# A change to a kernel

A Trainium2 kernel in raw Bass. Each change is traced through the code before it is run; then its result is given, and at the end why.

## The inputs

From the reference program:

~~~python
kernel_name = 'mk_prb_d1_jaxref_r4_e9b5a7'
_drawn_inputs = setup_inputs
def setup_inputs(seed: int=0):
    np.random.seed(seed)
    _w = jnp.asarray
    def _L0_attn_setup():
        import jax, jax.numpy as jnp
        import numpy as np
        D_MODEL = 256
        N_HEAD = 16
        SEQ = 512
        BATCH = 2
        key = jax.random.key(seed)
        x = jax.random.normal(key, (BATCH, SEQ, D_MODEL), dtype=jnp.float32)
        return {'x': x}
    _L0_attn_in = _L0_attn_setup()
    def _L0_ffn_setup():
        import jax, jax.numpy as jnp
        import numpy as np
        LORA_DIM = 16
        LORA_TOKEN_INDEX = 1
        B, S, D, H = (4, 512, 256, 1024)
        key = jax.random.key(seed)
        ks = jax.random.split(key, 6)
        x = jax.random.normal(ks[0], (B, S, D), dtype=jnp.float32)
        W1 = jax.random.normal(ks[1], (H, D), dtype=jnp.float32) * 0.02
        b1 = jnp.zeros((H,), dtype=jnp.float32)
        W2 = jax.random.normal(ks[2], (D, H), dtype=jnp.float32) * 0.02
        b2 = jnp.zeros((D,), dtype=jnp.float32)
        scale = jnp.asarray(0.001, dtype=jnp.float32)
        return {'x': x, 'W1': W1, 'b1': b1, 'W2': W2, 'b2': b2, 'scale': scale}
    _L0_ffn_in = _L0_ffn_setup()
    _d = {'L0_attn_x': _L0_attn_in['x'], 'L0_ffn_W1': _L0_ffn_in['W1'], 'L0_ffn_b1': _L0_ffn_in['b1'], 'L0_ffn_W2': _L0_ffn_in['W2'], 'L0_ffn_b2': _L0_ffn_in['b2'], 'L0_ffn_scale': _L0_ffn_in['scale']}
    _x0 = _d['L0_attn_x']
    _d['L0_attn_x'] = jax.random.normal(jax.random.fold_in(jax.random.key(seed), 1), (8, 1024, 256), dtype=_x0.dtype)
    del _x0
    return _d
def setup_inputs(seed=0):
    import zlib
    import numpy as np
    out = dict(_drawn_inputs(seed))
    spreads = {'L0_ffn_b1': (0.0, 0.313), 'L0_ffn_b2': (0.0, 0.1)}
    factors = {}
    for name, (base, spread) in spreads.items():
        noise = np.random.default_rng([zlib.crc32(name.encode()), seed]).standard_normal(out[name].shape)
        drawn = base * np.exp(spread * noise) if base else spread * noise
        out[name] = jnp.asarray(drawn.astype(out[name].dtype))
    for name, factor in factors.items():
        out[name] = (out[name] * factor).astype(out[name].dtype)
    return out
~~~

## The kernel

This version passes the check below.

~~~python
from contextlib import ExitStack
import concourse.bass as bass
from concourse import mybir
FP32 = mybir.dt.float32
FP32R = mybir.dt.float32r
FP16 = mybir.dt.float16
I32 = mybir.dt.int32
ALU = mybir.AluOpType
ACT = mybir.ActivationFunctionType
B, S, D, HID = 8, 1024, 256, 1024
P = 128
HEADS, HD = 16, 16
NT = S // P
DT = D // P
MT = HID // P
BANK = 512
GH = 4
GROUPS = HEADS // GH
VW = 32
QSCALE = 1024.0
EXP_SCALE = HD ** -0.5 / QSCALE ** 2
EPS = 1e-5
CHUNK = 512
TB = CHUNK // P
NLORA = 4
HEAD_ROWS = 4 * HD
SLOTS = [
    [(0, 0, 512)],
    [(1, 128, 384), (3, 384, 128)],
    [(0, 512, 512)],
    [(2, 256, 256), (6, 768, 256)],
    [(1, 512, 512)],
    [(4, 512, 512)],
    [(2, 512, 512)],
    [(5, 640, 384), (7, 896, 128)],
    [(3, 512, 512)],
]
NS = len(SLOTS)
HALF_DONE = (3, NS - 1)
SEQ = NS * GROUPS
ALL = B * SEQ
RING = 3
assert all(sum(n for _, _, n in segs) == BANK for segs in SLOTS)
assert sum(n for segs in SLOTS for _, _, n in segs) == sum(S - P * kb for kb in range(NT))
def columns(i):
    at = 0
    for kb, q0, n in SLOTS[i]:
        yield kb, q0, n, at, q0 == kb * P
        at += n
DIAG = [sum(c[4] for c in columns(i)) for i in range(NS)]
def masks_before(slot):
    return 2 * (slot // NS * sum(DIAG) + sum(DIAG[:slot % NS]))
PAIRS = SEQ // 2
BEHIND = {
    0: [("ffn1", 0, 0, 1)],
    1: [("ffn1", 0, 1, 2)],
    2: [("ffn1", 0, 2, MT)],
    3: [("ffn2", 0, 0, 8)],
    4: [("ffn2", 0, 8, 16)],
    5: [("ffn2", 0, 16, 24)],
    6: [("ffn2", 0, 24, 32)],
    7: [("ffn2", 0, 32, 40)],
    8: [("ffn2", 0, 40, 48)],
    9: [("ffn1", 1, 0, 1)],
    10: [("ffn1", 1, 1, 2)],
    11: [("ffn1", 1, 2, MT)],
    12: [("ffn2", 1, 0, 8)],
    13: [("ffn2", 1, 8, 16)],
    14: [("ffn2", 1, 16, 24)],
    15: [("ffn2", 1, 24, 32)],
    16: [("ffn2", 1, 32, 40)],
    17: [("ffn2", 1, 40, 48)],
}
FIRST_AHEAD = [("ffn1", 0, 0, 1)]
FIRST_BEHIND = {
    **BEHIND,
    0: [("ffn1", 0, 1, MT)],
    1: [("ffn2", 0, 0, 6)],
    2: [("ffn2", 0, 6, 12)],
    3: [("ffn2", 0, 12, 18)],
    4: [("ffn2", 0, 18, 24)],
    5: [("ffn2", 0, 24, 30)],
    6: [("ffn2", 0, 30, 36)],
    7: [("ffn2", 0, 36, 42)],
    8: [("ffn2", 0, 42, 48)],
}
def bursts(b):
    return (2, 11) if b else (0, 11)
HALF_PASSES = 3 * MT
FFN2_PASSES = DT * HALF_PASSES
HROWS = P // 2
LN_STATS, LN_RSTD, LN_APPLY, TURN_XN, SPLIT_PAIR, ADD_B2 = 2, 3, (3, 4), (4, 6), (10, 10), (7, 7)
SCALE_ODD, ADD_M1, SPLIT_XT, SPLIT_M1, ADD_M2, COPY_V, SPLIT_M2 = 9, 9, 11, 13, 15, 16, (17, 0)
FIRST_B2 = 4
PIECES = 4
XT_USES = 4
EARLY = (4, 4)
GELUS = 4
def early_before(b, c):
    return sum(EARLY) * b + sum(EARLY[:c])
def ahead(b, p):
    return FIRST_AHEAD if (b, p) == (0, 0) else ()
def behind(b, p):
    return (BEHIND if b else FIRST_BEHIND).get(p, ())
def heads_of(g):
    return slice(2 * GH * (g // 2) + g % 2, 2 * GH * (g // 2 + 1), 2)
def _uses():
    had, end = [0, 0], {}
    for b in range(B):
        for p in range(PAIRS):
            for what, c, first, until in (*ahead(b, p), *behind(b, p)):
                if what == "ffn1":
                    for m in range(first, until):
                        end[what, b, c, m] = m % 2, had[m % 2], len(end)
                        had[m % 2] += 1
                elif until == FFN2_PASSES:
                    end[what, b, c] = None, tuple(had), len(end)
                    had = [n + 1 for n in had]
    return end
USE = _uses()
assert len(USE) == B * (2 * MT + 2)
STACK_DMAS = 2 + GH
STORE_DMAS = 3
QUARTERS = P // VW
OUT_DMAS = QUARTERS * DT * 2
def attention_ffn(nc, x, w1t, w2t, b1, b2, scale, out):
    ctx = ExitStack()
    with ctx:
        def sb(name, shape, dt=FP32):
            return ctx.enter_context(nc.sbuf_tensor(name, shape, dt))
        def pb(name, shape):
            return ctx.enter_context(nc.psum_tensor(name, shape, FP32))
        def sem(name):
            return ctx.enter_context(nc.semaphore(name))
        k_dram = nc.dram_tensor("k_dram", [B, HEADS, HD, 2, S], FP16, kind="Internal").ap()
        q_dram = nc.dram_tensor("q_dram", [B, HEADS, HD, 2, 2, S], FP16, kind="Internal").ap()
        xt_dram = nc.dram_tensor("xt_dram", [B, 2, P, NT // 2, DT, QUARTERS, VW], FP32, kind="Internal").ap()
        even_dram = nc.dram_tensor("even_dram", [B, 2 * NLORA, D], FP32, kind="Internal").ap()
        q_stack = sb("q_stack", [P, 2, 2, S], FP16)
        k_stack = sb("k_stack", [P, 2, 2, S], FP16)
        probs = sb("probs", [P, RING, GH, BANK])
        v_ones = sb("v_ones", [P, NT, HEADS, VW])
        xn = sb("xn", [P, NT, D])
        xt_w2 = sb("xt_w2", [P, DT * S])
        xt = xt_w2[:, :].rearrange("p (t s) -> p t s", t=DT)
        w2 = xt_w2[:, :].rearrange("p (t o) -> p t o", t=MT)
        w1 = sb("w1", [P, DT, HID])
        xt_hi = sb("xt_hi", [P, DT, S], FP32R)
        xt_lo = sb("xt_lo", [P, DT, S], FP32R)
        xt_pair = sb("xt_pair", [P, 2, DT, S], FP16)
        w1_hi = sb("w1_hi", [P, DT, HID], FP32R)
        w1_lo = sb("w1_lo", [P, DT, HID], FP32R)
        w2_hi = sb("w2_hi", [P, MT, D], FP32R)
        w2_lo = sb("w2_lo", [P, MT, D], FP32R)
        xn_turned = sb("xn_turned", [P, NT // 2, DT, QUARTERS, VW])
        gelu = sb("gelu", [P, GELUS, CHUNK])
        g_hi = sb("g_hi", [P, MT, CHUNK], FP32R)
        g_lo = sb("g_lo", [P, MT, CHUNK], FP32R)
        even = sb("even", [P, 2 * NLORA, D])
        odd = sb("odd", [P, DT, 2 * NLORA])
        acc = sb("acc", [P, 2, DT, S // VW, VW])
        o_sb = sb("o_sb", [P, BANK])
        rden = sb("rden", [P, BANK // VW, 1])
        stats = sb("stats", [P, NT, 6])
        mean_var = sb("mean_var", [P, NT, 2])
        var_eps = sb("var_eps", [P, NT, 1])
        rstd = sb("rstd", [P, NT, 1])
        newton = sb("newton", [P, NT, 1])
        ident = xn_turned[:, 0, 0, :, :].rearrange("p k r -> p (k r)")
        b1_sb = sb("b1_sb", [P, MT])
        b2_sb = sb("b2_sb", [P, DT, VW])
        scale_sb = sb("scale_sb", [P, 1])
        scores = pb("scores", [P, 2, 2 * BANK])
        o_ps = pb("o_ps", [P, 2, BANK])
        work = pb("work", [P, 2, BANK])
        consts_in, b1_in = sem("consts_in"), sem("b1_in")
        ident_zero, ident_made, v_ones_made = sem("ident_zero"), sem("ident_made"), sem("v_ones_made")
        x_in = [sem(f"x_in{i}") for i in range(4)]
        acc_in = [sem("acc_in0"), sem("acc_in1")]
        w1_in, w2_in = sem("w1_in"), sem("w2_in")
        turned, turned_out = sem("turned"), sem("turned_out")
        xt_in = [sem("xt_in0"), sem("xt_in1")]
        stacks_in = [sem("stacks_in0"), sem("stacks_in1")]
        even_out, even_in, out_stored = sem("even_out"), sem("even_in"), sem("out_stored")
        xn_half_ready = sem("xn_half_ready")
        first_t, first_hi, first_lo = sem("first_t"), sem("first_hi"), sem("first_lo")
        first_xt_hi, first_xt_lo = sem("first_xt_hi"), sem("first_xt_lo")
        first_w1 = sem("first_w1")
        first_rows, first_even = sem("first_rows"), sem("first_even")
        first_stacks = sem("first_stacks")
        sel_zero, sel_made, spread = sem("sel_zero"), sem("sel_made"), sem("spread")
        pair_out = [sem(f"pair_out{t}") for t in range(DT)]
        scores_ready, exp_done, masked, pv_done = sem("scores_ready"), sem("exp_done"), sem("masked"), sem("pv_done")
        o_evac = [sem("o_evac0"), sem("o_evac1")]
        work_ready = sem("work_ready")
        work_free = [sem("work_free0"), sem("work_free1")]
        g_split, m2_added, gelu_early = sem("g_split"), sem("m2_added"), sem("gelu_early")
        w1_ready, w2_ready = sem("w1_ready"), sem("w2_ready")
        xn_ready, pair_ready, xt_split, v_ready = sem("xn_ready"), sem("pair_ready"), sem("xt_split"), sem("v_ready")
        o_added, ffn_added, w2_half_free = sem("o_added"), sem("ffn_added"), sem("w2_half_free")
        chain = sem("chain")
        block = ctx.enter_context(nc.Block())
        sel = q_stack[:, 1, :, :].rearrange("p u s -> p (u s)")[:, 0:8 * P].rearrange("p (k u a m) -> p k u a m", k=2, u=2, a=2)
        first_bank = [work[:, 0, :], work[:, 1, :], o_ps[:, 0, :], o_ps[:, 1, :]]
        def x_quarter(eng, b, i):
            blocks = slice(NT // 4 * i, NT // 4 * (i + 1))
            eng.dma_start(xn[:, blocks, :], x[b, :, :].rearrange("(t p) d -> p t d", p=P)[:, blocks, :])\
               .then_inc(x_in[i], 16)
        def acc_quarter(eng, b, j):
            eng.dma_start(acc[VW * j:VW * (j + 1), b % 2, :, :, :],
                          x[b, :, :].rearrange("(a r) (t j c) -> j r t a c", r=VW, t=DT, j=QUARTERS)[j]).then_inc(acc_in[b % 2], 16)
        def out_quarter(eng, b, half, t, j):
            rows = slice(BANK // VW * half, BANK // VW * (half + 1))
            eng.dma_start(out[b, :, :].rearrange("(a r) (t j c) -> j r t a c", r=VW, t=DT, j=QUARTERS)[j, :, t, rows, :],
                          acc[VW * j:VW * (j + 1), b % 2, t, rows, :]).then_inc(out_stored, 16)
        def q_part(eng, b, t, part):
            heads = slice(HEADS // DT * t, HEADS // DT * (t + 1))
            eng.dma_start(q_dram[b, heads, :, :, part, :].rearrange("h c a s -> (h c) a s"),
                          xt_pair[:, part, t, :].unsqueeze(1).broadcast_to([P, 2, S])).then_inc(pair_out[t], 16)
        def stacks_half(eng, b, g, h, tok=slice(0, S)):
            rows = slice(HEAD_ROWS * h, HEAD_ROWS * (h + 1))
            n = tok.stop - tok.start
            eng.dma_start(q_stack[rows, g % 2, :, tok],
                          q_dram[b, heads_of(g), :, :, :, tok].rearrange("(u h) c a e s -> h (c a e) u s", h=2)[h])\
               .then_inc(stacks_in[g % 2], 16)
            for u in range(GH // 2):
                eng.dma_start(k_stack[rows, g % 2, u, tok],
                              k_dram[b, heads_of(g), :, :, tok].rearrange("(u h) c a s -> u h (c a) s", h=2)[u, h]
                              .unsqueeze(1).broadcast_to([2 * HD, 2, n])).then_inc(stacks_in[g % 2], 16)
        @block.sync
        def _(sp):
            def load_x(b):
                for i in range(4):
                    x_quarter(sp, b, i)
            def load_acc(b):
                for j in range(QUARTERS):
                    acc_quarter(sp, b, j)
            def store_acc(b, half, t):
                sp.wait_ge(o_added, 2 * (GROUPS * b + 2 * t + 1) + half + 1)
                sp.wait_ge(ffn_added, 2 * DT * b + DT * half + t + 1)
                for j in range(QUARTERS // 2 if (b, half, t) == (B - 1, 1, 1) else QUARTERS):
                    out_quarter(sp, b, half, t, j)
            def load_w1():
                sp.dma_start(w1[:, :, :], w1t.rearrange("(t p) h -> p t h", p=P)).then_inc(w1_in, 16)
            def load_w2():
                sp.dma_start(w2, w2t.rearrange("(t p) o -> p t o", p=P)).then_inc(w2_in, 16)
            def store_even(b):
                sp.dma_start(even_dram[b, :, :], xn[1:1 + 4 * NLORA:2, 0, :]).then_inc(even_out, 16)
            def load_even(b):
                sp.wait_ge(even_out, 16 * b)
                sp.dma_start(even[:, :, :], even_dram[b, :, :].partition_broadcast(P)).then_inc(even_in, 16)
            def store_k(b, t):
                heads = slice(HEADS // DT * t, HEADS // DT * (t + 1))
                sp.wait_ge(pair_ready, DT * b + t + 1)
                sp.dma_start(k_dram[b, heads, :, :, :].rearrange("h c a s -> (h c) a s"),
                             xt_pair[:, :, t, :]).then_inc(pair_out[t], 16)
            def store_heads(b, t):
                store_k(b, t)
                for part in range(2):
                    q_part(sp, b, t, part)
            def load_stacks(b, g):
                sp.wait_ge(pair_out[g // 2], 16 * STORE_DMAS * (b + 1))
                for h in range(2):
                    stacks_half(sp, b, g, h)
            def store_turned(b, half):
                sp.wait_ge(turned, 2 * (b - 1) + half + 1)
                sp.dma_start(xt_dram[b, half, :, :, :, :, :].rearrange("p n t k r -> p (n t k r)"),
                             xn_turned[:, :, :, :, :].rearrange("p n t k r -> p (n t k r)")).then_inc(turned_out, 16)
            def load_xt(b, half):
                sp.wait_ge(turned_out, 16 * (2 * (b - 1) + half + 1))
                for t in range(DT):
                    for k in range(QUARTERS):
                        sp.dma_start(xt[VW * k:VW * (k + 1), t, BANK * half:BANK * (half + 1)],
                                     xt_dram[b, half, :, :, t, k, :].rearrange("(i c) n r -> c n i r", i=QUARTERS))\
                          .then_inc(xt_in[half], 16)
            def scored(slots):
                sp.wait_ge(scores_ready, 2 * slots)
            x_quarter(sp, 0, 0)
            x_quarter(sp, 0, 2)
            load_w1()
            load_w2()
            store_k(0, 0)
            q_part(sp, 0, 0, 0)
            sp.wait_ge(pair_out[0], 16 * STORE_DMAS)
            for h in range(2):
                stacks_half(sp, 0, 0, h, slice(BANK, S))
            store_heads(0, 1)
            sp.wait_ge(first_stacks, 2)
            load_stacks(0, 1)
            load_acc(0)
            for b in range(B):
                more = b + 1 < B
                if more:
                    sp.wait_ge(v_ready, GROUPS * (b + 1))
                    if b == 0:
                        sp.wait_ge(first_rows, 2)
                    load_x(b + 1)
                    if b:
                        sp.wait_ge(w1_ready, b)
                    else:
                        sp.wait_ge(first_w1, NLORA)
                    load_w1()
                if b:
                    store_acc(b - 1, 1, 0)
                    store_acc(b - 1, 1, 1)
                scored(SEQ * b + NS)
                load_stacks(b, 2)
                if more:
                    if b:
                        sp.wait_ge(out_stored, 16 * OUT_DMAS * b)
                    load_acc(b + 1)
                    sp.wait_ge(xn_ready, b + 2)
                    store_even(b + 1)
                    store_turned(b + 1, 0)
                    sp.wait_ge(m2_added, b + 1)
                    load_even(b + 1)
                if more:
                    store_turned(b + 1, 1)
                    sp.wait_ge(w2_ready, 2 * b + 2)
                    load_xt(b + 1, 0)
                    load_xt(b + 1, 1)
                scored(SEQ * b + 2 * NS)
                load_stacks(b, 3)
                store_acc(b, 0, 0)
                if more:
                    store_heads(b + 1, 0)
                    store_heads(b + 1, 1)
                    sp.wait_ge(xt_split, b + 1)
                    load_w2()
                    scored(SEQ * b + 3 * NS)
                    load_stacks(b + 1, 0)
                store_acc(b, 0, 1)
                if more:
                    scored(SEQ * (b + 1))
                    load_stacks(b + 1, 1)
            store_acc(B - 1, 1, 0)
            store_acc(B - 1, 1, 1)
            sp.wait_ge(out_stored, 16 * OUT_DMAS * B)
        @block.gpsimd
        def _(pool):
            pool.memset(ident, 0.0).then_inc(ident_zero, 1)
            pool.memset(v_ones[:, :, :, HD:HD + 1], 1.0)
            pool.memset(v_ones[:, :, :, HD + 1:VW], 0.0).then_inc(v_ones_made, 1)
            pool.wait_ge(ident_zero, 1)
            pool.affine_select(out=ident, in_=ident, compare_op=ALU.not_equal, fill=1.0, base=0,
                               pattern=[[-1, P]], channel_multiplier=1).then_inc(ident_made, 1)
            pool.memset(sel, 0.0).then_inc(sel_zero, 1)
            pool.wait_ge(sel_zero, 1)
            pool.wait_ge(ident_made, 1)
            for k in range(2):
                for u in range(GH // 2):
                    one = ident[:, HEAD_ROWS * u:HEAD_ROWS * (u + 1)].rearrange("p (h g c) -> p h g c", h=2, g=2)[:, :, 0, :]
                    for part in range(2):
                        rows = sel[:, k, u, part, :].rearrange("p (h c a e) -> p h c a e", h=2, c=HD, a=2)
                        rows = rows[:, :, :, :, part] if k else rows[:, :, :, part, :]
                        ins = pool.tensor_copy(rows, one.unsqueeze(3).broadcast_to([P, 2, HD, 2]))
            ins.then_inc(sel_made, 1)
            pool.wait_ge(xn_ready, 1)
            for g in range(GROUPS):
                pool.tensor_copy(v_ones[:, :, heads_of(g), 0:HD],
                                 xn[:, :, :].rearrange("p t (h d) -> p t h d", h=HEADS)[:, :, heads_of(g), :])\
                    .then_inc(v_ready, 1)
            for slot in range(ALL):
                if not DIAG[slot % NS]:
                    continue
                for half in range(2):
                    pool.wait_ge(exp_done, 2 * slot + half + 1)
                    for _, _, _, at, diagonal in columns(slot % NS):
                        if diagonal:
                            blk = probs[:, slot % RING, 2 * half:2 * half + 2, at:at + P]
                            pool.affine_select(out=blk, in_=blk, compare_op=ALU.is_ge, fill=0.0, base=0,
                                               pattern=[[0, 2], [1, P]], channel_multiplier=-1).then_inc(masked, 1)
        @block.scalar
        def _(act):
            def exps(slot):
                for half in range(2):
                    act.wait_ge(scores_ready, 2 * slot + half + 1)
                    act.activation(probs[:, slot % RING, 2 * half:2 * half + 2, :].rearrange("p h q -> p (h q)"),
                                   scores[:, half, :], ACT.Exp, scale=EXP_SCALE).then_inc(exp_done, 1)
            def copy_even(half):
                act.wait_ge(first_rows, half + 1)
                act.copy(even[:, NLORA * half:NLORA * (half + 1), :].rearrange("p i d -> p (i d)"),
                         work[:, :, :].rearrange("p a n -> p (a n)"))\
                   .then_inc(first_even, 1)
            def gelus(b, c):
                for m in range(MT):
                    bank, had, end = USE["ffn1", b, c, m]
                    done = MT * (2 * b + c) + m
                    if m < EARLY[c]:
                        act.wait_ge(work_free[bank], had + 1)
                        act.activation(gelu[:, m % GELUS, :], gelu[:, m % GELUS, :], ACT.Gelu,
                                       bias=b1_sb[:, m:m + 1]).then_inc(gelu_early, 1)
                        continue
                    act.wait_ge(work_ready, end + 1)
                    act.wait_ge(g_split, done + 1 - GELUS)
                    act.activation(gelu[:, m % GELUS, :], work[:, bank, :], ACT.Gelu,
                                   bias=b1_sb[:, m:m + 1]).then_inc(work_free[bank], 1)
            x_quarter(act, 0, 1)
            x_quarter(act, 0, 3)
            act.dma_start(scale_sb[:, :], scale.partition_broadcast(P)).then_inc(consts_in, 16)
            act.dma_start(b1_sb[:, :], b1).then_inc(b1_in, 16)
            for j in range(QUARTERS):
                act.dma_start(b2_sb[VW * j:VW * (j + 1), :, :],
                              b2.rearrange("(t j c) -> j t c", t=DT, j=QUARTERS)[j].partition_broadcast(VW))\
                   .then_inc(consts_in, 16)
            for u in range(XT_USES):
                act.wait_ge(first_t, u + 1)
                act.activation(xt_pair[:, 0, u // 2, BANK * (u % 2):BANK * (u % 2 + 1)], first_bank[u], ACT.Copy,
                               scale=QSCALE).then_inc(first_hi, 1)
            act.wait_ge(pair_ready, 1)
            q_part(act, 0, 0, 1)
            def high_xt(u):
                act.wait_ge(first_lo, u + 1)
                act.copy(xt_hi[:, u // 2, BANK * (u % 2):BANK * (u % 2 + 1)], first_bank[u]).then_inc(first_xt_hi, 1)
            for u in range(2):
                high_xt(u)
            act.wait_ge(spread, 1)
            act.copy(k_stack[:, 0, :, 0:BANK], scores[:, 0, :].rearrange("p (u s) -> p u s", u=2)).then_inc(first_stacks, 1)
            for u in range(2, XT_USES):
                high_xt(u)
            copy_even(0)
            exps(0)
            copy_even(1)
            exps(1)
            act.wait_ge(b1_in, 16)
            for b in range(B):
                for p in range(PAIRS):
                    slot = SEQ * b + 2 * p
                    for ahead in (slot + 2, slot + 3):
                        if ahead < ALL:
                            exps(ahead)
                    if p in bursts(b):
                        gelus(b, bursts(b).index(p))
            act.wait_ge(o_added, 2 * GROUPS * B)
            act.wait_ge(ffn_added, 2 * DT * B)
            for j in range(QUARTERS // 2, QUARTERS):
                out_quarter(act, B - 1, 1, 1, j)
        @block.tensor
        def _(pe):
            def bank_for(*piece):
                bank, had, _ = USE[piece]
                if had:
                    pe.wait_ge(work_free[bank], had)
                return bank
            def scores_of(slot):
                b, g, i = slot // SEQ, slot // NS % GROUPS, slot % NS
                if slot == 0:
                    pe.wait_ge(first_stacks, 2)
                elif slot == 2:
                    pe.wait_ge(stacks_in[0], 16 * STACK_DMAS)
                elif i == 0:
                    pe.wait_ge(stacks_in[g % 2], 16 * STACK_DMAS * (2 * b + g // 2 + 1))
                for half in range(2):
                    if 2 * slot + half >= 2:
                        pe.wait_ge(exp_done, 2 * slot + half - 1)
                    for kb, q0, n, at, _ in columns(i):
                        for h in range(2):
                            rows = slice(HEAD_ROWS * h, HEAD_ROWS * (h + 1))
                            last = pe.matmul(scores[:, half, h * BANK + at:h * BANK + at + n],
                                             k_stack[rows, g % 2, half, kb * P:(kb + 1) * P],
                                             q_stack[rows, g % 2, half, q0:q0 + n], start=at == 0, stop=True,
                                             skip_group_check=True)
                    last.then_inc(scores_ready, 1)
            def times_v(slot):
                b, g, i = slot // SEQ, slot // NS % GROUPS, slot % NS
                if i == 0:
                    pe.wait_ge(v_ready, GROUPS * b + g + 1)
                pe.wait_ge(exp_done, 2 * slot + 2)
                masks = masks_before(slot) + DIAG[i]
                for kb, q0, n, at, diagonal in columns(i):
                    half = q0 // BANK
                    if diagonal:
                        masks += 1
                        pe.wait_ge(masked, masks)
                    if kb == 0 and slot >= NS:
                        pe.wait_ge(o_evac[half], GROUPS * b + g)
                    for j in range(GH):
                        last = pe.matmul(o_ps[VW * j:VW * (j + 1), half, q0 % BANK:q0 % BANK + n],
                                         v_ones[:, kb, heads_of(g).start + 2 * j, :], probs[:, slot % RING, j, at:at + n],
                                         start=kb == 0, stop=True, skip_group_check=True)
                last.then_inc(pv_done, 1)
            def ffn1(b, c, first, until):
                tok = slice(CHUNK * c, CHUNK * (c + 1))
                if c == 0 and first == 0:
                    if b:
                        pe.wait_ge(w1_ready, b)
                        pe.wait_ge(xt_split, b)
                    else:
                        pe.wait_ge(first_xt_lo, 3)
                        pe.wait_ge(first_even, 2)
                for m in range(first, until):
                    if b == 0 and c == 0 and m % 2 == 0:
                        pe.wait_ge(first_w1, m // 2 + 1)
                    hid = slice(P * m, P * (m + 1))
                    bank = bank_for("ffn1", b, c, m)
                    passes = [(w, xx, t) for t in range(DT) for w, xx in ((w1_hi, xt_hi), (w1_hi, xt_lo), (w1_lo, xt_hi))]
                    for n, (w, xx, t) in enumerate(passes):
                        last = pe.matmul(work[:, bank, :], w[:, t, hid], xx[:, t, tok],
                                         start=n == 0, stop=n == len(passes) - 1)
                    last.then_inc(work_ready, 1)
            def ffn2(b, c, first, until):
                if first == 0:
                    pe.wait_ge(w2_ready, 2 * b + 1)
                    for bank, had in enumerate(USE["ffn2", b, c][1]):
                        pe.wait_ge(work_free[bank], had)
                passes = [(gg, w, m) for m in range(MT) for gg, w in ((g_hi, w2_hi), (g_lo, w2_hi), (g_hi, w2_lo))]
                for n in range(first, until):
                    turned_round, at = divmod(n, HALF_PASSES)
                    gg, w, m = passes[at]
                    if not turned_round and at % 3 == 0:
                        pe.wait_ge(g_split, MT * (2 * b + c) + m + 1)
                    if n == HALF_PASSES // 2:
                        pe.wait_ge(w2_ready, 2 * b + 2)
                    for h in (1, 0) if turned_round else (0, 1):
                        t = h ^ turned_round
                        rows = slice(HROWS * h, HROWS * (h + 1))
                        last = pe.matmul(work[:, t, :], w[rows, m, P * t:P * (t + 1)], gg[rows, m, :],
                                         start=n == 0, stop=n == FFN2_PASSES - 1, skip_group_check=True)
                    if (c, n) == (1, HALF_PASSES + HALF_PASSES // 2 - 1):
                        last.then_inc(w2_half_free, 1)
                if until == FFN2_PASSES:
                    last.then_inc(work_ready, 1)
            pe.wait_ge(ident_made, 1)
            for u in range(XT_USES):
                pe.wait_ge(xn_half_ready if u == 0 else xn_ready, 1)
                for t in range(BANK // P):
                    last = pe.transpose(first_bank[u][:, P * t:P * (t + 1)],
                                        xn[:, 4 * (u % 2) + t, P * (u // 2):P * (u // 2 + 1)], ident)
                last.then_inc(first_t, 1)
            pe.wait_ge(sel_made, 1)
            pe.wait_ge(first_lo, 1)
            for k in range(2):
                for u in range(GH // 2):
                    for part in range(2):
                        last = pe.matmul(scores[:, k, BANK * u:BANK * (u + 1)], sel[:, k, u, part, :],
                                         xt_pair[:, part, 0, 0:BANK], start=part == 0, stop=part == 1)
                last.then_inc(spread, 1)
            def spread_even(half):
                for i in range(NLORA):
                    row = 2 * (NLORA * half + i) + 1
                    last = pe.matmul(work[:, i // 2, D * (i % 2):D * (i % 2 + 1)],
                                     ident[:, row:row + 1].broadcast_to([P, P]), xn[:, 0, :], start=i % 2 == 0, stop=True,
                                     skip_group_check=True)
                last.then_inc(first_rows, 1)
            pe.wait_ge(first_xt_lo, 2)
            spread_even(0)
            scores_of(0)
            pe.wait_ge(first_even, 1)
            spread_even(1)
            scores_of(1)
            for b in range(B):
                for p in range(PAIRS):
                    slot = SEQ * b + 2 * p
                    for _, *arg in ahead(b, p):
                        ffn1(b, *arg)
                    if slot + 2 < ALL:
                        scores_of(slot + 2)
                    end = (b, p) == (B - 1, PAIRS - 1)
                    if slot == 0:
                        pe.wait_ge(first_xt_lo, XT_USES)
                    if not end:
                        times_v(slot)
                        times_v(slot + 1)
                    if slot + 3 < ALL:
                        scores_of(slot + 3)
                    for what, *arg in behind(b, p):
                        if what == "ffn1":
                            ffn1(b, *arg)
                        else:
                            ffn2(b, *arg)
                    if end:
                        times_v(slot)
                        times_v(slot + 1)
        @block.vector
        def _(dve):
            links = [0]
            def link(ins):
                links[0] += 1
                ins.then_inc(chain, 1)
                dve.wait_ge(chain, links[0])
            def ln_stats(b):
                for t in range(NT):
                    if t % (NT // 4) == 0:
                        dve.wait_ge(x_in[t // (NT // 4)], 16 * b + 16)
                    ins = dve.bn_stats(stats[:, t, :], xn[:, t, :])
                link(ins)
                for t in range(NT):
                    ins = dve.bn_aggr(mean_var[:, t, :], stats[:, t, :])
                link(ins)
            def ln_rstd():
                link(dve.tensor_scalar(var_eps[:, :, :], mean_var[:, :, 1:2], EPS, None, ALU.add))
                link(dve.tensor_scalar(newton[:, :, :].bitcast(I32), var_eps[:, :, :].bitcast(I32), 1, None,
                                       ALU.logical_shift_right))
                link(dve.tensor_scalar(rstd[:, :, :].bitcast(I32), newton[:, :, :].bitcast(I32), -1.0,
                                       float(0x5F3759DF), ALU.mult, ALU.add))
                for _ in range(3):
                    link(dve.scalar_tensor_tensor(newton[:, :, :], rstd[:, :, :], -0.5, rstd[:, :, :], ALU.mult, ALU.mult))
                    link(dve.tensor_tensor(newton[:, :, :], newton[:, :, :], var_eps[:, :, :], ALU.mult))
                    link(dve.scalar_tensor_tensor(rstd[:, :, :], newton[:, :, :], 1.5, rstd[:, :, :], ALU.add, ALU.mult))
            def ln_apply(half, done):
                for t in range(NT // 2 * half, NT // 2 * (half + 1)):
                    ins = dve.tensor_scalar(xn[:, t, :], xn[:, t, :], mean_var[:, t, 0:1], rstd[:, t, :],
                                            ALU.subtract, ALU.mult)
                if done is not None:
                    ins.then_inc(done, 1)
            def evacuated(*piece):
                bank, had, _ = USE[piece]
                dve.wait_ge(work_free[bank], had + 1)
            def turn_xn(half):
                for n in range(2):
                    blocks = slice(2 * n, 2 * n + 2)
                    ins = dve.transpose(xn_turned[:, blocks, :, :, :].rearrange("p n t k r -> p (n t k r)"),
                                        xn[:, NT // 2 * half + 2 * n:NT // 2 * half + 2 * n + 2, :]
                                        .rearrange("p n d -> p (n d)"))
                ins.then_inc(turned, 1)
            def split_pair(b, t):
                for half in range(2):
                    dve.wait_ge(xt_in[half], 16 * DT * QUARTERS * b)
                dve.wait_ge(pair_out[t], 16 * STORE_DMAS * b)
                link(dve.tensor_scalar(xt_pair[:, 0, t, :], xt[:, t, :], QSCALE, None, ALU.mult))
                dve.scalar_tensor_tensor(xt_pair[:, 1, t, :], xt[:, t, :], QSCALE, xt_pair[:, 0, t, :],
                                         ALU.mult, ALU.subtract).then_inc(pair_ready, 1)
            def split(hi, lo, full, done):
                link(dve.tensor_copy(hi, full))
                dve.tensor_tensor(lo, full, hi.bitcast(FP32), ALU.subtract).then_inc(done, 1)
            def scale_odd(b):
                dve.wait_ge(xt_in[0], 16 * DT * QUARTERS * b)
                rows = xt[:, :, 2:2 + 4 * NLORA:2]
                link(dve.tensor_scalar(odd[:, :, :], rows, scale_sb[:, 0:1], None, ALU.mult))
            def split_pieces(hi, lo, full, done, count=PIECES):
                n = hi.shape[1] // count
                pieces = [slice(n * i, n * (i + 1)) for i in range(count)]
                for cols in pieces:
                    ins = dve.tensor_copy(hi[:, cols], full[:, cols])
                link(ins)
                for cols in pieces:
                    ins = dve.tensor_tensor(lo[:, cols], full[:, cols], hi[:, cols].bitcast(FP32), ALU.subtract)
                ins.then_inc(done, 1)
            def split_xt():
                split_pieces(xt_hi[:, :, :].rearrange("p t s -> p (t s)"), xt_lo[:, :, :].rearrange("p t s -> p (t s)"),
                             xt_w2[:, :], xt_split)
            def copy_v(g):
                dve.tensor_copy(v_ones[:, :, heads_of(g), 0:HD],
                                xn[:, :, :].rearrange("p t (h d) -> p t h d", h=HEADS)[:, :, heads_of(g), :])\
                   .then_inc(v_ready, 1)
            def add_m1(b):
                dve.wait_ge(w1_in, 16 * b + 16)
                dve.wait_ge(even_in, 16 * b)
                for t in range(DT):
                    for i in range(NLORA):
                        part = w1[:, t, D * i:D * (i + 1)]
                        ins = dve.scalar_tensor_tensor(part, even[:, i, :], odd[:, t, i:i + 1], part, ALU.mult, ALU.add)
                link(ins)
            def split_m1():
                split_pieces(w1_hi[:, :, :].rearrange("p t h -> p (t h)"), w1_lo[:, :, :].rearrange("p t h -> p (t h)"),
                             w1[:, :, :].rearrange("p t h -> p (t h)"), w1_ready)
            def add_m2(b, rows=slice(0, HID // D)):
                dve.wait_ge(w2_in, 16 * b + 16)
                if b == 0:
                    dve.wait_ge(first_even, 2)
                step = HID // D
                cols = D // NLORA
                w2_v = w2.rearrange("p (c t) o -> p c t o", t=DT)
                for t in range(DT):
                    for i in range(NLORA):
                        part = w2_v[:, rows, t, cols * i:cols * (i + 1)]
                        ins = dve.scalar_tensor_tensor(
                            part, even[:, NLORA + i, :].rearrange("p (a c) -> p c a", c=step)[:, rows, :],
                            odd[:, t, NLORA + i:NLORA + i + 1], part, ALU.mult, ALU.add)
                if rows.stop < step:
                    link(ins)
                else:
                    ins.then_inc(m2_added, 1)
                    dve.wait_ge(m2_added, b + 1)
            def split_m2(half):
                rows = slice(MT // 2 * half, MT // 2 * (half + 1))
                split_pieces(w2_hi[:, rows, :].rearrange("p t o -> p (t o)"), w2_lo[:, rows, :].rearrange("p t o -> p (t o)"),
                             w2[:, rows, :].rearrange("p t o -> p (t o)"), w2_ready, PIECES // 2)
            def add_b2(b, t):
                dve.wait_ge(acc_in[b % 2], 16 * QUARTERS * (b // 2 + 1))
                part = acc[:, b % 2, t, :, :]
                link(dve.tensor_tensor(part, part, b2_sb[:, t, :].unsqueeze(1).broadcast_to([P, S // VW, VW]), ALU.add))
            def evac_o(slot):
                b, g, half = slot // SEQ, slot // NS % GROUPS, HALF_DONE.index(slot % NS)
                dve.wait_ge(pv_done, slot + 1)
                dve.transpose(o_sb[:, :], o_ps[:, half, :]).then_inc(o_evac[half], 1)
                dve.wait_ge(o_evac[half], slot // NS + 1)
                o_t = o_sb[:, :].rearrange("p (a c) -> p a c", c=VW)
                link(dve.reciprocal(rden[:, :, :], o_t[:, :, HD:HD + 1]))
                link(dve.tensor_tensor(o_t[:, :, 0:HD], o_t[:, :, 0:HD],
                                       rden[:, :, :].broadcast_to([P, BANK // VW, HD]), ALU.mult))
                part = acc[:, b % 2, g // 2, BANK // VW * half:BANK // VW * (half + 1), HD * (g % 2):HD * (g % 2 + 1)]
                dve.tensor_tensor(part, part, o_t[:, :, 0:HD], ALU.add).then_inc(o_added, 1)
                dve.wait_ge(o_added, 2 * (slot // NS) + half + 1)
            def add_ffn(b, c):
                _, had, end = USE["ffn2", b, c]
                dve.wait_ge(work_ready, end + 1)
                for t in range(DT):
                    dve.transpose(o_sb[:, :], work[:, t, :]).then_inc(work_free[t], 1)
                    dve.wait_ge(work_free[t], had[t] + 1)
                    part = acc[:, b % 2, t, CHUNK // VW * c:CHUNK // VW * (c + 1), :]
                    dve.tensor_tensor(part, part, o_sb[:, :].rearrange("p (a c) -> p a c", c=VW), ALU.add)\
                       .then_inc(ffn_added, 1)
                    dve.wait_ge(ffn_added, 2 * DT * b + DT * c + t + 1)
            def copy_early(b, c, first, until):
                for m in range(first, min(until, EARLY[c])):
                    bank, _, end = USE["ffn1", b, c, m]
                    dve.wait_ge(work_ready, end + 1)
                    dve.tensor_copy(gelu[:, m % GELUS, :], work[:, bank, :]).then_inc(work_free[bank], 1)
            def split_gelu(b, c, first=0, until=MT):
                for m in range(first, until):
                    if m < EARLY[c]:
                        dve.wait_ge(gelu_early, early_before(b, c) + m + 1)
                    else:
                        evacuated("ffn1", b, c, m)
                    split(g_hi[:, m, :], g_lo[:, m, :], gelu[:, m % GELUS, :], g_split)
            dve.wait_ge(v_ones_made, 1)
            ln_stats(0)
            ln_rstd()
            ln_apply(0, xn_half_ready)
            ln_apply(1, xn_ready)
            for u in range(XT_USES):
                tok = slice(BANK * (u % 2), BANK * (u % 2 + 1))
                dve.wait_ge(first_hi, u + 1)
                ins = dve.scalar_tensor_tensor(xt_pair[:, 1, u // 2, tok], first_bank[u], QSCALE,
                                               xt_pair[:, 0, u // 2, tok], ALU.mult, ALU.subtract)
                ins.then_inc(first_lo, 1)
                if u % 2:
                    dve.wait_ge(first_lo, u + 1)
                    dve.sem_inc(pair_ready, 1)
            dve.wait_ge(consts_in, 16 * (1 + QUARTERS))
            def low_xt(u):
                tok = slice(BANK * (u % 2), BANK * (u % 2 + 1))
                dve.wait_ge(first_xt_hi, u + 1)
                if u % 2 == 0:
                    link(dve.tensor_scalar(odd[:, u // 2, :], first_bank[u][:, 2:2 + 4 * NLORA:2], scale_sb[:, 0:1], None, ALU.mult))
                dve.tensor_tensor(xt_lo[:, u // 2, tok], first_bank[u], xt_hi[:, u // 2, tok].bitcast(FP32), ALU.subtract)\
                   .then_inc(first_xt_lo, 1)
            for u in range(2):
                low_xt(u)
            dve.wait_ge(spread, 2)
            dve.tensor_copy(q_stack[:, 0, :, 0:BANK], scores[:, 1, :].rearrange("p (u s) -> p u s", u=2))\
               .then_inc(first_stacks, 1)
            for u in range(2, XT_USES):
                low_xt(u)
            def first_w1_quarter(i):
                cols = slice(D * i, D * (i + 1))
                for t in range(DT):
                    ins = dve.scalar_tensor_tensor(w1[:, t, cols], even[:, i, :], odd[:, t, i:i + 1], w1[:, t, cols],
                                                   ALU.mult, ALU.add)
                link(ins)
                split(w1_hi[:, :, cols], w1_lo[:, :, cols], w1[:, :, cols], first_w1)
            def first_burst():
                half = MT // 2
                low, high = (xx[:, 0:half, :].rearrange("p t o -> p (t o)") for xx in (w2_lo, w2_hi))
                full = w2[:, 0:half, :].rearrange("p t o -> p (t o)")
                add_m2(0, slice(0, 2))
                copy_early(0, 0, 1, 2)
                link(dve.tensor_copy(high, full))
                for m in range(2, EARLY[0]):
                    copy_early(0, 0, m, m + 1)
                split_gelu(0, 0, 0, half)
                dve.tensor_tensor(low, full, high.bitcast(FP32), ALU.subtract).then_inc(w2_ready, 1)
                split_gelu(0, 0, half, MT)
                add_m2(0, slice(2, 4))
                split_m2(1)
            dve.wait_ge(w1_in, 16)
            dve.wait_ge(first_even, 1)
            for i in range(NLORA - 1):
                first_w1_quarter(i)
            copy_early(0, 0, 0, 1)
            first_w1_quarter(NLORA - 1)
            first_burst()
            for b in range(B):
                more = b + 1 < B
                for p in range(PAIRS):
                    slot = SEQ * b + 2 * p
                    end = (b, p) == (B - 1, PAIRS - 1)
                    def evac_slots():
                        for s in (slot, slot + 1):
                            if s % NS in HALF_DONE:
                                evac_o(s)
                    if p == SPLIT_M2[0] and more:
                        dve.wait_ge(w2_half_free, b + 1)
                        split_m2(0)
                    if b == 0 and p == 1:
                        dve.wait_ge(acc_in[0], 16 * QUARTERS)
                    if b == 0 and p == FIRST_B2:
                        for t in range(DT):
                            add_b2(0, t)
                    if p not in bursts(b) and not end:
                        evac_slots()
                    if p == SPLIT_M2[1] and b:
                        split_m2(1)
                    for what, *arg in behind(b, p):
                        if what == "ffn1" and (b or p):
                            copy_early(b, *arg)
                            if arg[2] == MT:
                                split_gelu(b, arg[0])
                        elif what == "ffn2" and arg[2] == FFN2_PASSES:
                            add_ffn(b, arg[0])
                    if p in bursts(b) or end:
                        evac_slots()
                    if more:
                        if p == LN_STATS:
                            ln_stats(b + 1)
                        if p == LN_RSTD:
                            ln_rstd()
                        if p == LN_APPLY[0]:
                            ln_apply(0, None)
                        if p == LN_APPLY[1]:
                            ln_apply(1, xn_ready)
                            dve.wait_ge(xn_ready, b + 2)
                        for half in range(2):
                            if p == TURN_XN[half]:
                                if b or half:
                                    dve.wait_ge(turned_out, 16 * (2 * b + half))
                                turn_xn(half)
                        for t in range(DT):
                            if p == SPLIT_PAIR[t]:
                                split_pair(b + 1, t)
                        for t in range(DT):
                            if p == ADD_B2[t]:
                                add_b2(b + 1, t)
                        if p == SCALE_ODD:
                            scale_odd(b + 1)
                        if p == SPLIT_XT:
                            split_xt()
                        if p == COPY_V:
                            for g in range(GROUPS - 1):
                                copy_v(g)
                        if p == ADD_M1:
                            add_m1(b + 1)
                        if p == SPLIT_M1:
                            split_m1()
                        if p == PAIRS - 1:
                            copy_v(GROUPS - 1)
                        if p == ADD_M2:
                            add_m2(b + 1)
def kernel(**inputs):
    import numpy as np
    import concourse.bacc as bacc
    from concourse.bass_utils import run_bass_kernel_spmd
    nc = bacc.Bacc("TRN2", target_bir_lowering=False, num_devices=1)
    arrays = {
        "x": np.ascontiguousarray(inputs["L0_attn_x"]),
        "w1t": np.ascontiguousarray(np.transpose(inputs["L0_ffn_W1"])),
        "w2t": np.ascontiguousarray(np.transpose(inputs["L0_ffn_W2"])),
        "b1": np.ascontiguousarray(np.transpose(np.reshape(inputs["L0_ffn_b1"], (MT, P)))),
        "b2": np.reshape(inputs["L0_ffn_b2"], (D,)),
        "scale": np.reshape(inputs["L0_ffn_scale"], (1,)),
    }
    args = [nc.dram_tensor(n, a.shape, mybir.dt.from_np(a.dtype), kind="ExternalInput").ap() for n, a in arrays.items()]
    args.append(nc.dram_tensor("out", (B, S, D), FP32, kind="ExternalOutput").ap())
    attention_ffn(nc, *args)
    r = run_bass_kernel_spmd(nc, [arrays], core_ids=[0])
    return r.results[0]["out"]
~~~

## The check

Each version is built for the chip and then run in the instruction-level simulator with its race detector on. The run must end, and the outputs must be finite and agree with the reference within bounds. A version can fail by a data race, a semaphore race, a deadlock, NaN or inf, wrong values, a read of memory that it has not written, or a refusal by the build. The simulator fills memory that was never written with NaN and refuses most reads of bytes that still belong to an earlier tile. The race detector takes semaphore waits and drains, with what follows from them, as order. Queue order serves between TensorE's matmuls and transposes, except in the row-tile case below; on another engine it does not order a compute instruction's write after an earlier compute instruction's read, whatever the distance. It also counts as data races, when nothing orders them, two engines on one PSUM bank and 32-partition quadrant, reads included; two matmuls from different row tiles of one tiling mode into one bank and quadrant; and two Pool instructions in which different Q7 cores both read or both write the same 16 partitions, the cores being counted from each operand's start partition. A wait on an engine's compute instruction covers its earlier compute instructions. Most reads of SBUF or PSUM bytes last written under another tensor's name are refused, padding included.

## Change 1, to the kernel above

~~~diff
--- before.py
+++ after.py
@@ -53,23 +53,23 @@
 PAIRS = SEQ // 2
 BEHIND = {
     0: [("ffn1", 0, 0, 1)],
-    1: [("ffn1", 0, 1, 2)],
-    2: [("ffn1", 0, 2, MT)],
-    3: [("ffn2", 0, 0, 8)],
-    4: [("ffn2", 0, 8, 16)],
-    5: [("ffn2", 0, 16, 24)],
-    6: [("ffn2", 0, 24, 32)],
-    7: [("ffn2", 0, 32, 40)],
-    8: [("ffn2", 0, 40, 48)],
+    1: [("ffn1", 0, 1, MT)],
+    2: [("ffn2", 0, 0, 6)],
+    3: [("ffn2", 0, 6, 13)],
+    4: [("ffn2", 0, 13, 20)],
+    5: [("ffn2", 0, 20, 27)],
+    6: [("ffn2", 0, 27, 34)],
+    7: [("ffn2", 0, 34, 41)],
+    8: [("ffn2", 0, 41, 48)],
     9: [("ffn1", 1, 0, 1)],
-    10: [("ffn1", 1, 1, 2)],
-    11: [("ffn1", 1, 2, MT)],
-    12: [("ffn2", 1, 0, 8)],
-    13: [("ffn2", 1, 8, 16)],
-    14: [("ffn2", 1, 16, 24)],
-    15: [("ffn2", 1, 24, 32)],
-    16: [("ffn2", 1, 32, 40)],
-    17: [("ffn2", 1, 40, 48)],
+    10: [("ffn1", 1, 1, MT)],
+    11: [("ffn2", 1, 0, 6)],
+    12: [("ffn2", 1, 6, 13)],
+    13: [("ffn2", 1, 13, 20)],
+    14: [("ffn2", 1, 20, 27)],
+    15: [("ffn2", 1, 27, 34)],
+    16: [("ffn2", 1, 34, 41)],
+    17: [("ffn2", 1, 41, 48)],
 }
 FIRST_AHEAD = [("ffn1", 0, 0, 1)]
 FIRST_BEHIND = {
@@ -85,7 +85,7 @@
     8: [("ffn2", 0, 42, 48)],
 }
 def bursts(b):
-    return (2, 11) if b else (0, 11)
+    return (1, 10) if b else (0, 10)
 HALF_PASSES = 3 * MT
 FFN2_PASSES = DT * HALF_PASSES
 HROWS = P // 2
~~~

### Trace

1. The diff, hunk by hunk.
 - `BEHIND` 1..8: `ffn1` chunk 0 now ends at pair 1 instead of 2. `ffn2` chunk 0 spreads over pairs 2..8 with cuts 0, 6, 13, 20, 27, 34, 41, 48 instead of multiples of 8. It touches `work`, `gelu`, `g_hi`, `g_lo`, `work_ready`, `work_free`, `g_split`, `w2_ready`.
 - `BEHIND` 9..17: the same for chunk 1. `ffn1` ends at pair 10, and `ffn2` has the same cuts over pairs 11..17. It also touches `w2_half_free`.
 - `bursts`: (2, 11) becomes (1, 10) for b > 0, and (0, 11) becomes (0, 10) for b = 0. This moves the ScalarE `gelus` and the late `evac_slots` on VectorE.
 - `FIRST_BEHIND` keeps its own entries 0..8 (cuts at multiples of 6) and inherits the new 9..17.

2. Coverage. Chunk 0: 0-6-13-20-27-34-41-48 has no gap and ends at `FFN2_PASSES` = 48. Chunk 1 has the same list. `ffn1` covers 0, then 1..8. `_uses` records `ffn2` at `until == FFN2_PASSES`, with both `had` counts as before. Order per batch stays eight `ffn1`, one `ffn2`, eight `ffn1`, one `ffn2`, so 18 entries each, and `assert len(USE)` holds. `work_free` and `work_ready` numbers do not change.

3. Can the earlier burst deadlock? For b = 1, p = 1, slot = 38. TensorE does `scores_of(40)`, `times_v(38)`, `times_v(39)`, `scores_of(41)`, then `ffn1` m = 1..7. ScalarE does `exps(40)`, `exps(41)`, then `gelus(1,0)`. VectorE did `copy_early` m = 0 at p = 0, and at p = 1 copies m = 1..3 and then splits. `gelus` m = 0..3 wait for those copies. m = 4 waits for `g_split` of m = 0, which needs only `gelu_early` of m = 0. Nothing points at a later pair.

4. The evacuation order changes. At p = 1 the slots are i = 2, 3, and i = 3 is in `HALF_DONE`, so `evac_o` of half 0 now comes after the split. Who needs it? `if kb == 0 and slot >= NS: pe.wait_ge(o_evac[half], ...)` at the next group's i = 0, batch slot 9, in pair 4. At p = 10 the slots are 20 and 21 (i = 2, 3), and the next need is slot 27 in pair 13. TensorE reaches `ffn1` of pairs 1 and 10 without either evacuation, so no cycle forms.

5. `w2` waits. `ffn2(b,0)` starts at pair 2 and waits for `w2_ready` 2b+1, supplied by `split_m2(0)` at p = 17 of the previous batch. n = 12 lies in 6..13 (pair 3) and waits for 2b+2, supplied by `split_m2(1)` at p = 0. `split_m2(1)` overwrites the upper half after `add_ffn(b-1, 1)` at p = 17, which waited for the last pass. This closes.

6. `w2_half_free` is raised at n = 24 + 12 - 1 = 35, inside 34..41, pair 16. VectorE waits for it at p = 17 before `split_m2(0)`. Later passes 36..47 use m = 4..7 only, so the lower half is free.

7. `g_hi` and `g_lo`: `split_gelu(b,1)` at p = 10 follows `add_ffn(b,0)` at p = 8. `split_gelu(b,0)` at p = 1 follows `add_ffn(b-1,1)`. `split_xt` at p = 11 follows `split_gelu(b,1)`, whose waits cover all of `ffn1`'s reads of `xt_hi` and `xt_lo`. These close.

8. Row tiles in `ffn2`. `rows = slice(HROWS * h, HROWS * (h + 1))` splits the contraction into partitions 0-63 (h = 0) and 64-127 (h = 1), two row tiles of 64 rows. `t = h ^ turned_round` selects the bank. In the first round (n = 0..23) h = 0 writes `work` bank 0 and h = 1 writes bank 1. In the turned round (n = 24..47) h = 1 writes bank 0 and h = 0 writes bank 1. Both write all four quadrants. The Trainium skill's PSUM page says two TensorE writes from different row tiles of one tiling mode into one bank and quadrant collide, and that software must synchronise them; queue order does not serve here.

9. Within one round each bank has one row tile. The only crossing inside `ffn2` is from n = 23 to n = 24. Issue order there is:
 - n = 23, h = 0, t = 0
 - n = 23, h = 1, t = 1
 - n = 24, h = 1, t = 0
 - n = 24, h = 0, t = 1
 
 Question: what orders n = 23 h = 0 into bank 0 before n = 24 h = 1 into bank 0?

10. Before the change the cut lay exactly at 24: (16, 24) then (24, 32), and (18, 24) then (24, 30) in `FIRST_BEHIND`. Between the two calls TensorE ran `scores_of(slot + 2)`, two `times_v` and `scores_of(slot + 3)` of the next pair. With q the next pair's slot, `scores_of(q + 3)` waits for `exp_done` at 2(q+3)-1, which is the exp of slot q+2's half 0. That exp waits for `scores_ready` of a matmul issued after n = 23. A wait on an engine's compute instruction covers its earlier compute instructions, so pass 23 was complete before pass 24 was issued.

11. After the change pass 24 lies inside (20, 27): pair 5 for chunk 0 of b > 0 and pair 14 for chunk 1 of every batch. Waits inside the loop between n = 23 and 24: `if not turned_round and at % 3 == 0` is false at n = 24, since `divmod(24, 24)` gives `turned_round` = 1. `if n == HALF_PASSES // 2` is n = 12 only. `first == 0` is false. The last `g_split` wait is at n = 21 and is met by VectorE; it says nothing of pass 23. So nothing orders the pair.

12. Could same-tile order save it? h = 1 at n = 24 follows h = 1 at n = 23, both in one row tile, but h = 1 at n = 23 has no order against h = 0 at n = 23. The opposite order `(1, 0)` in the turned round puts one matmul between the two writers of each bank, not a wait. The two N = 512 streams of different row tiles may run at once. Bank 1 has the same crossing: n = 23 h = 1 against n = 24 h = 0.

13. First occurrence: b = 0 still uses the 24 cut for chunk 0, so the first one is b = 0, pair 14, chunk 1, passes 20..26. It occurs on every schedule and again in every later chunk.

14. Ranking: steps 2 to 7 close, with no cycle, no changed semaphore count and no stale buffer. Steps 8 to 13 give an unordered pair of TensorE writes from different row tiles into one PSUM bank and quadrant. The forecast is a data race of the PSUM bank kind, reported in batch 0 at pass 24 of chunk 1's second matmul.

Verdict before the run: it fails with a data race (chance of passing: 4 in 100).

### Result

The version failed with a data race.

~~~text
PsumBankConflict: PSUM bank conflict (core 0): PE WRITE(work) and the earlier PE WRITE(work) both use PSUM bank 6, partitions 0-31, and nothing orders them: the earlier instruction is PE instruction #603 and engine PE is only synchronized with PE instructions through #580. PSUM collision: two Tensor Engine matmuls from different row tiles (stationary operands at SBUF partitions 0 and 64, tiling mode 64x128) write the same PSUM bank quadrant (partitions 0-127 and 0-127) without ordering. The PE array runs different row tiles of one tiling mode concurrently; on trn2 this is NRT error 1004 (PSUM_COLLISION) at 4 or more fp32 columns per matmul and silently wrong sums at 1-2 columns.
Prior Instruction I-4023 :  PE Matmult out=[dt.float32@work_set:[[1024, 128], [1, 512]]] in=[dt.float32r@g_hi_set+3584:[[4096, 64], [1, 512]], dt.float32r@w2_lo_set+1792:[[2048, 64], [1, 128]]] start_tensor_calc=False stop_tensor_calc=False tile_size=(64, 128) tile_position=(0, 0) 
Current Instruction I-4025 :  PE Matmult out=[dt.float32@work_set:[[1024, 128], [1, 512]]] in=[dt.float32r@g_hi_set+262144:[[4096, 64], [1, 512]], dt.float32r@w2_hi_set+131072:[[2048, 64], [1, 128]]] start_tensor_calc=False stop_tensor_calc=False tile_size=(64, 128) tile_position=(64, 0) 
~~~

## Trying a fix

Step 11 found this. I-4023 is pass 23, h = 0 (`g_hi`, `w2_lo`, tile position (0, 0)); I-4025 is pass 24, h = 1 (tile position (64, 0)). Both write `work` bank 0, the message's bank 6; PE is synchronized only through #580, short of #603.

~~~diff
--- before.py
+++ after.py
@@ -58,6 +58,6 @@
     3: [("ffn2", 0, 6, 13)],
     4: [("ffn2", 0, 13, 20)],
-    5: [("ffn2", 0, 20, 27)],
-    6: [("ffn2", 0, 27, 34)],
+    5: [("ffn2", 0, 20, 24)],
+    6: [("ffn2", 0, 24, 34)],
     7: [("ffn2", 0, 34, 41)],
     8: [("ffn2", 0, 41, 48)],
@@ -67,6 +67,6 @@
     12: [("ffn2", 1, 6, 13)],
     13: [("ffn2", 1, 13, 20)],
-    14: [("ffn2", 1, 20, 27)],
-    15: [("ffn2", 1, 27, 34)],
+    14: [("ffn2", 1, 20, 24)],
+    15: [("ffn2", 1, 24, 34)],
     16: [("ffn2", 1, 34, 41)],
     17: [("ffn2", 1, 41, 48)],
~~~

Pass 24 now opens pairs 6 and 15, after `scores_of(slot + 3)` has waited for an exp that follows scores issued after pass 23. Both banks are thus ordered. Coverage stays 0 to 48, the counts in `USE` are unchanged, and pass 35 remains in pair 16. The early bursts and seven-pair spread stay. The remaining risk is a fault of the earlier bursts that the first error hid; the waits show none. Chance of passing: 93 in 100.

The patched version passed the check.

The run confirms that a cut at 24 orders the crossing of both banks, and that the earlier bursts hide no second fault; the patched version was not run on a chip. It cures the fault: the score waits of pairs 6 and 15 now stand between passes 23 and 24. It gives up the even cut: pairs 5 and 14 have four passes, pairs 6 and 15 ten. No run tested either hunk alone.

## Why change 1 failed

The rule is in the message and in the Trainium skill's PSUM page: different row tiles of one tiling mode may not write one bank and quadrant unordered. Before the change the cut at 24 put the next pair's scores and their `exp_done` waits between the two rounds. A chip would be harmed too: error 1004 at 4 or more fp32 columns, and this matmul has 512.

The trace in hindsight. The forecast was right. Step 11 decided it, and step 13 placed it in batch 0, pair 14. Step 10 named the protection that the old cut at 24 gave, and the patched version restores it. The result confirms the missing order of steps 11 and 12. The failing run stopped at the conflict and does not settle the moved evacuations, but the patched version keeps the `ffn1` pairs and the changed `bursts`, so steps 3 and 4 are supported there. Its second `w2_ready` wait falls at pass 12, in pairs 3 and 12 where the new `BEHIND` cuts apply, and `w2_half_free` is still raised at pass 35, in pair 16, before VectorE waits for it at p = 17.

To carry over. When a run of row-tiled matmuls is cut anew into slices, find the pass at which the row tiles swap PSUM banks, and check that a wait covering the last pass before the swap still stands between the two; a slice boundary may have been the only place that supplied it.
